# A change to a kernel

A Trainium2 kernel in raw Bass. Each change is traced through the code before it is run; then its result is given, and at the end why.

## The inputs

From the reference program:

~~~python
kernel_name = 'mk_gnn_resnorm_d2_gnn_r32_39a6f3'
~~~

The reference program's inputs, by name, type and shape:

~~~text
x: float32 [10000, 512]
src: int32 [15000]
dst: int32 [15000]
L0_gnn_W_l: float32 [3, 512, 512]
L0_gnn_W_r: float32 [3, 512, 512]
L0_gnn_b: float32 [3, 512]
L0_gnn_ln_g: float32 [3, 512]
L0_gnn_ln_b: float32 [3, 512]
L1_gnn_Wq: float32 [512, 512]
L1_gnn_Wk: float32 [512, 512]
L1_gnn_Wv: float32 [512, 512]
L1_gnn_Wo: float32 [512, 512]
L1_gnn_ln1_g: float32 [512]
L1_gnn_ln1_b: float32 [512]
L1_gnn_ln2_g: float32 [512]
L1_gnn_ln2_b: float32 [512]
L1_gnn_W1: float32 [512, 64]
L1_gnn_b1: float32 [64]
L1_gnn_W2: float32 [64, 512]
L1_gnn_b2: float32 [512]
~~~

## The kernel

This version passes the check below. Parts that the changes do not touch are left out, as marked.

~~~python
import numpy as np
import concourse.bass as bass
from concourse import mybir
from contextlib import ExitStack
F32 = mybir.dt.float32
F32R = mybir.dt.float32r
I32 = mybir.dt.int32
ALU = mybir.AluOpType
ACT = mybir.ActivationFunctionType
AX = mybir.AxisListType
P = 128
D = 512
KC = D // P
NODES, EDGES = 10000, 15000
LAYERS, HEADS, DFF = 3, 8, 64
DK = D // HEADS
TS, CB = 8, 12
CS = 4
CU = CB // CS
TT = max(-(-NODES // (P * TS)), -(-EDGES // (P * CB)))
TILES, CHUNKS = TT * TS, TT * CB
NP, EP = TILES * P, CHUNKS * P
# ... lines 23 to 28 stand in the diff
    late = max(-(-lag // (units * rate)) for _, lag, rate in stages)
    def turn(i, guard):
        for unit in range(units):
            for j in range(max(rate for _, _, rate in stages)):
                for stage, lag, rate in stages:
                    at, item = divmod(unit * rate + j - lag, units * rate)
                    if j >= rate or (guard and not 0 <= i + at < TT):
                        continue
                    stage(i + at if guard or at else i, item)
    for i in range(1 + late):
        turn(i, True)
    with eng.Fori(1 + late, TT) as i:
        turn(i, False)
    for i in range(TT, TT + late):
        turn(i, True)
def wait(eng, semaphore, count):
    if not isinstance(count, int) or count > 0:
        eng.wait_ge(semaphore, count)
def build(nc, t, out):
    ctx = ExitStack()
    with ctx:
        def sem(name):
            return ctx.enter_context(nc.semaphore(name))
# ... lines 52 to 56 left out
        agg = dram("agg", [NP, AW])
# ... lines 58 to 65 left out
        def sb(name, shape, dt=F32):
            size = int(np.prod(shape[1:])) * mybir.dt.size(dt)
            top[0] = -(-top[0] // 32) * 32
            tensor = nc.alloc_sbuf_tensor_at(name, shape, dt, offset=top[0])
            top[0] += size
            return tensor
# ... lines 72 to 100 left out
        E = sb("E", [P, CS, P], F32R)
        O = sb("O", [P, CS, AW])
        lr = sb("lr", [CHUNKS, AW])
        fx = sb("fx", [CHUNKS, AW])
        fy = sb("fy", [CHUNKS, AW])
# ... lines 106 to 108 left out
        zlo = sb("zlo", [P, 2, D], F32R)
        zo = sb("zo", [P, 4, D])
# ... lines 111 to 129 stand in the diff
        whi = sb("whi", [P, 2, KC, D], F32R)
        wlo = sb("wlo", [P, 2, KC, D], F32R)
# ... lines 132 to 145 stand in the diff
        assert top[0] <= weights
# ... lines 147 to 154 stand in the diff
        values_end = top[0]
        top[0] = weights + 4 * KC * D * 2
# ... lines 157 to 186 left out
        d_y = sb("d_y", [P, TS, D])
        d_yt = sb("d_yt", [P, 2, D])
        d_f = sb("d_f", [DFF, 2, P])
# ... lines 190 to 196 left out
        top[0] = weights + 4 * KC * D
        d_s2 = sb("d_s2", [P, 2, D])
        assert top[0] <= weights + 8 * KC * D
        top[0] = weights + 12 * KC * D
        d_s3 = sb("d_s3", [P, 2, D])
# ... lines 202 to 207 stand in the diff
        assert top[0] <= weights + 24 * KC * D
        assert d_end <= weights, (d_end, weights)
# ... lines 210 to 212 left out
        zero = sb("zero", [P, 4, AW])
        assert top[0] <= nc.sbuf_usable_end
        bank = [ctx.enter_context(nc.psum_tensor(f"bank{i}", [P, 512], F32)) for i in range(8)]
        idx_in, tables, zero_set, zeroed, prep = map(sem, ("idx_in", "tables", "zero_set", "zeroed", "prep"))
        src_in, eps_set = sem("src_in"), sem("eps_set")
        pool_go, dve_go = sem("pool_go"), sem("dve_go")
        w_in, w_hi, w_lo = map(sem, ("w_in", "w_hi", "w_lo"))
        r_in = sem("r_in")
        gathered, scattered, lrow_out = ring("gathered", CS), ring("scattered", CS), ring("lrow_out", CS)
        z_in, z_out, zr_in = ring("z_in", 4), ring("z_out", 4), ring("zr_in", 4)
        b_in, z_tp, z_hi, z_lo, z_mm, z_ev, get2_set = map(
            sem, ("b_in", "z_tp", "z_hi", "z_lo", "z_mm", "z_ev", "get2_set"))
        get_set, put_set, hi_done, lo_done, eq_done, summed, out_main, out_extra = map(
            sem, ("get_set", "put_set", "hi_done", "lo_done", "eq_done", "summed", "out_main", "out_extra"))
        lr_in, carried, fix_in, fixed, fix_out = map(sem, ("lr_in", "carried", "fix_in", "fixed", "fix_out"))
        ring8, ring4, store4 = ring("ring8", 8), ring("ring4", 4), ring("store4", 4)
        xr_in = ring("xr_in", 4)
        inv_max, inv_done, an_done, tposed, nhi, nlo, mm_done, h_done = map(
            sem, ("inv_max", "inv_done", "an_done", "tposed", "nhi", "nlo", "mm_done", "h_done"))
        bn, ag, var_d, sd_done, rc, rs_done, nrm, g_mul, g_add, y_done = map(
            sem, ("bn", "ag", "var_d", "sd_done", "rc", "rs_done", "nrm", "g_mul", "g_add", "y_done"))
        h_out, qk_out = ring("h_out", 4), ring("qk_out", 4)
        a_add, q_ev, k_ev = map(sem, ("a_add", "q_ev", "k_ev"))
# ... lines 236 to 242 stand in the diff
            sem, ("s2_done", "s3_done", "o_done", "nrm2", "g_mul2", "g_add2"))
# ... lines 244 to 249 stand in the diff
        R4_D = R4_A + 2 * TT * 32
        ST_V, ST_D = LAYERS * 2 * TT, (LAYERS + 1) * 2 * TT
# ... lines 252 to 255 left out
        def _(eng):
            eng.dma_start(src_i[:, :], t["src_cols"]).then_inc(src_in, 16)
            for tile, name in ((dst_i, "dst_cols"), (nxt_i, "next_cols"), (ends_i, "ends"),
                               (drow, "dst_rows")):
                eng.dma_start(tile[:, :], t[name]).then_inc(idx_in, 16)
# ... lines 261 to 271 stand in the diff
                eng.wait_ge(out_extra, g + 1)
                eng.dma_start(lrows[bass.ds(i * CB + s, 1), :], O[P - 1:P, s % CS, :]).then_inc(lrow_out[s % CS], 16)
            def carries(a):
                for s in range(CS):
# ... lines 276 to 305 stand in the diff
                    eng.dma_start(ain[:, s % 4, :], agg[rows(i, s), :]).then_inc(ring4[s % 4], 16)
                def store(i, s):
                    g = (l * TT + i) * TS + s
                    eng.wait_ge(y_done, g + 1)
                    eng.dma_start(xs[rows(i, s), :], y[:, s % 4, :]).then_inc(store4[s % 4], 16)
                def load_x(i, s):
                    wait(eng, y_done, (l * TT + i) * TS + s - 3)
                    eng.dma_start(xin[:, s % 4, :], x_now[rows(i, s), :]).then_inc(xr_in[s % 4], 16)
                def load_z(i, s):
# ... lines 315 to 328 stand in the diff
                eng.wait_ge(nrm, A0 + i * TS + s + 1)
                eng.dma_start(hs[rows(i, s), :], a_h[:, s % 4, :]).then_inc(h_out[s % 4], 16)
            def a_store_qk(i, s):
                g = i * TS + s
                eng.wait_ge(q_ev, g + 1)
                eng.dma_start(qs[rows(i, s), :], a_q[:, s % 4, :]).then_inc(qk_out[s % 4], 16)
# ... lines 335 to 346 stand in the diff
                eng.dma_start(vs[rows(i, s), :], v_o[:, s % 4, :]).then_inc(store4[s % 4], 16)
            in_turns(eng, TS, [(v_load, 0), (v_store, 10)])
            eng.wait_ge(m_step, 14)
            eng.dma_start(ends_m, m_ce[:, :, :].rearrange("p a h -> p (a h)")).then_inc(ends_out, 16)
            eng.wait_ge(ends_out, 16)
# ... lines 352 to 359 stand in the diff
            carries(3)
# ... lines 361 to 366 stand in the diff
                eng.dma_start(d_a[:, s % 4, :], agg[rows(i, s), :]).then_inc(ring4[s % 4], 16)
            def d_load_h(i, s):
                wait(eng, h_done, A0 + i * TS + s - 3)
# ... lines 370 to 373 left out
            def d_store(i, s):
                eng.wait_ge(o_done, i * TS + s + 1)
                eng.dma_start(out[rows(i, s), :], d_o[:, s % 4, :]).then_inc(store4[s % 4], 16)
            in_turns(eng, TS, [(d_load, 0), (d_load_h, 5), (d_load_again, 16), (d_store, 21)])
            for s in range(4):
                eng.wait_ge(store4[s], 16 * (ST_D + 2 * TT))
        @block.gpsimd
        def _(eng):
            last_row = eng.to_reg(NP - 1)
            eng.memset(zero[:, :, :], 0.0).then_inc(zero_set, 1)
# ... lines 384 to 449 left out
            def a_sums(i, s):
                g = i * TS + s
                eng.wait_ge(ring4[s % 4], R4_A + 32 * (2 * i + s // 4 + 1))
                wait(eng, nrm, A0 + g - 3)
                eng.tensor_tensor(a_sum[:, s % 4, :], a_x3[:, s % 4, :], a_x0[:, s % 4, :], ALU.add).then_inc(a_add, 1)
            in_turns(eng, TS, [(a_sums, 0)])
            for s in range(4):
                eng.wait_ge(qk_out[s], 32 * 2 * TT)
            def gather_kq(i, s):
                g = i * CB + s
                wait(eng, b_mul, g - 3)
                if s % CS == 0:
                    eng.tensor_copy(get_now[:, s:s + CS], src_i[:, bass.ds(g, CS)]).then_inc(get_set, 1)
                    eng.tensor_copy(get_now2[:, s:s + CS], dst_i[:, bass.ds(g, CS)]).then_inc(get2_set, 1)
                    eng.wait_ge(get_set, (LAYERS * TT + i) * CU + s // CS + 1)
                    eng.wait_ge(get2_set, i * CU + s // CS + 1)
                eng.sem_inc(pool_go, 1)
                for tile, row, source in ((b_k, get_now, ks), (b_q, get_now2, qs)):
                    eng.indirect_dma_start(
                        out=tile[:, s % CS, :], out_offset=None, in_=source,
                        in_offset=bass.IndirectOffsetOnAxis(ap=row[:, s:s + 1], axis=0)).then_inc(kq_in[s % CS], 16)
            in_turns(eng, CB, [(gather_kq, 0)])
            for s in range(4):
# ... lines 473 to 479 stand in the diff
                wait(eng, tposed, D0 + g - 1)
                eng.tensor_tensor(d_n[:, s % 2, :].rearrange("p (h d) -> p h d", h=HEADS),
                                  d_a[:, s % 4, 0:D].rearrange("p (h d) -> p h d", h=HEADS),
                                  d_z[:, s % 4, 1, :].unsqueeze(2).broadcast_to([P, HEADS, DK]),
                                  ALU.mult).then_inc(an_done, 1)
# ... lines 485 to 500 stand in the diff
            def segment_sums(a, i, s):
                g = (a * TT + i) * CB + s
                o = s % 2
                eng.wait_ge(eq_done, g + 1)
                eng.wait_ge(hi_done, g + 1)
                wait(eng, out_main, g - 1)
                eng.matmul(bank[o][:, 0:D], E[:, s % CS, :], Ghi[:, s % CS, :], start=True, stop=False)
                eng.wait_ge(lo_done, g + 1)
                eng.matmul(bank[o][:, 0:D], E[:, s % CS, :], Glo[:, s % CS, :], start=False, stop=True)
                wait(eng, out_extra, g - 1)
                if a < 3:
                    last = eng.matmul(bank[2 + o][:, 0:HEADS], E[:, s % CS, :], ones_r[:, 0:HEADS], start=True, stop=True)
                else:
                    c = bass.ds(i * CB + s, 1)
                    eng.matmul(bank[2 + o][:, 0:HEADS], E[:, s % CS, :], ex_hi[:, c, :].rearrange("p c h -> p (c h)"), start=True, stop=False)
                    last = eng.matmul(bank[2 + o][:, 0:HEADS], E[:, s % CS, :], ex_lo[:, c, :].rearrange("p c h -> p (c h)"), start=False, stop=True)
                last.then_inc(summed, 1)
# ... lines 518 to 524 left out
            def transpose4(into, tile):
                for k in range(KC):
                    last = eng.transpose(into[:, k * P:(k + 1) * P], tile[:, k * P:(k + 1) * P], ident[:, :])
                return last
            def product3(into, terms):
                step, steps = 0, len(terms) * KC * 3
                for hi, lo, w in terms:
                    for k in range(KC):
                        b = slice(k * P, (k + 1) * P)
                        for left, right in ((hi, whi), (hi, wlo), (lo, whi)):
                            last = eng.matmul(into, left[:, b], right[:, w, k, :], start=step == 0, stop=step == steps - 1)
                            step += 1
                return last
            for l in range(LAYERS):
                eng.wait_ge(w_hi, 2 * l + 1)
                eng.wait_ge(w_lo, 2 * l + 1)
                def z_transposes(i, s):
# ... lines 542 to 545 left out
                def z_products(i, s):
                    g = (l * TT + i) * TS + s
                    o = s % 2
# ... lines 549 to 555 stand in the diff
                def transposes(i, s):
                    g = (l * TT + i) * TS + s
# ... lines 558 to 560 left out
                    transpose4(bank[2 + o], an[:, o, :]).then_inc(tposed, 1)
                def products(i, s):
# ... lines 563 to 566 left out
                    product3(bank[o][:, :], [(ahi[:, o, :], alo[:, o, :], 0)]).then_inc(mm_done, 1)
                in_turns(eng, TS, [(transposes, 2), (products, 4)])
            eng.wait_ge(w_hi, 2 * LAYERS + 2)
            eng.wait_ge(w_lo, 2 * LAYERS + 2)
# ... lines 571 to 586 left out
            eng.wait_ge(q_ev, TILES)
            def v_transposes(i, s):
# ... lines 589 to 591 left out
                transpose4(bank[s % 2], v_h[:, s, :]).then_inc(v_tp, 1)
            def v_products(i, s):
# ... lines 594 to 596 left out
                product3(bank[2 + s % 2][:, :], [(v_hi[:, s % 2, :], v_lo[:, s % 2, :], 0)]).then_inc(v_mm, 1)
            in_turns(eng, TS, [(v_transposes, 0), (v_products, 2)])
# ... lines 599 to 605 left out
                              ident[0:CHUNKS, 0:CHUNKS]).then_inc(m_pe, 1)
            eng.wait_ge(m_step, 24)
# ... lines 608 to 616 stand in the diff
                eng.wait_ge(an_done, A0 + g + 1)
                transpose4(bank[s % 2], d_n[:, s % 2, :]).then_inc(tposed, 1)
            def d_products(i, s):
                g = i * TS + s
                o = s % 2
                wait(eng, h_done, A0 + g - 1)
                eng.wait_ge(nlo, D0 + g + 1)
                product3(bank[2 + o][:, :], [(d_hi[:, o, :], d_lo[:, o, :], 0)]).then_inc(mm_done, 1)
# ... lines 625 to 631 stand in the diff
                wait(eng, f_r, g)
                eng.wait_ge(f_t, g + 1)
                for k in range(KC):
                    last = eng.matmul(bank[5][0:DFF, 0:P], w1[:, k, :], d_yt[:, s % 2, k * P:(k + 1) * P],
                                      start=k == 0, stop=k == KC - 1)
                last.then_inc(f_1, 1)
            def f_second(i, s):
                g = i * TS + s
                wait(eng, s2_done, g - 1)
                eng.matmul(bank[6 + s % 2][:, :], ones_r[0:1, :], b2_hi[:, :], start=True, stop=False)
# ... lines 642 to 651 stand in the diff
                if a == 3:
                    eng.wait_ge(gx_done, i * CB + s + 1)
                else:
                    eng.wait_ge(gathered[s % CS], 16 * ((a * TT + i) * CU + s // CS + 1))
                wait(eng, summed, g - 3)
                eng.activation(Ghi[:, s % CS, :], (Gx if a == 3 else G)[:, s % CS, :], ACT.Copy).then_inc(hi_done, 1)
            def take_sums(a, i, s):
                g = (a * TT + i) * CB + s
                eng.wait_ge(summed, g + 1)
                wait(eng, scattered[s % CS], 16 * ((a * TT + i) * CU + s // CS))
                wait(eng, lrow_out[s % CS], 16 * ((a * TT + i) * CU + s // CS))
                eng.activation(O[:, s % CS, 0:D], bank[s % 2][:, 0:D], ACT.Copy).then_inc(out_main, 1)
            def deviation(i, s, sems, base, sd_t, mv_t, n):
# ... lines 665 to 681 stand in the diff
                        eng.wait_ge(inv_done, g + 1)
                    eng.wait_ge(ring4[s % 4], 16 * (2 * (l * TT + i) + s // 4 + 1))
                    wait(eng, tposed, g - 1)
                    eng.activation(an[:, s % 2, :], ain[:, s % 4, 0:D], ACT.Copy, scale=inv_n[:, bass.ds(i * TS + s, 1)]).then_inc(an_done, 1)
                def split_nodes(i, s):
# ... lines 687 to 689 left out
                    wait(eng, mm_done, g - 1)
                    eng.activation(ahi[:, o, :], bank[2 + o][:, :], ACT.Copy).then_inc(nhi, 1)
                def normalise(i, s):
# ... lines 693 to 696 left out
                    eng.activation(hn[:, s % 4, :], h[:, o, :], ACT.Identity, bias=sd[:, o, 2:3],
# ... lines 698 to 706 stand in the diff
                wait(eng, tposed, A0 + g - 3)
                wait(eng, h_out[s % 4], 16 * (2 * i + s // 4))
                eng.activation(a_h[:, s % 4, :], a_sum[:, s % 4, :], ACT.Identity, bias=a_sd[:, s % 2, 2:3],
                               scale=a_sd[:, s % 2, 1:2]).then_inc(nrm, 1)
            def a_split(i, s):
                g = A0 + i * TS + s
                eng.wait_ge(tposed, g + 1)
                wait(eng, mm_done, g - 1)
                eng.activation(a_hi[:, s % 2, :], bank[s % 2][:, :], ACT.Copy).then_inc(nhi, 1)
            def take_q(i, s):
                g = i * TS + s
                eng.wait_ge(mm_done, A0 + g + 1)
                wait(eng, qk_out[s % 4], 32 * (2 * i + s // 4))
# ... lines 720 to 727 stand in the diff
                eng.wait_ge(v_tp, g + 1)
                wait(eng, v_mm, g - 1)
                eng.activation(v_hi[:, s % 2, :], bank[s % 2][:, :], ACT.Copy).then_inc(v_hid, 1)
            def v_finish(i, s):
                eng.wait_ge(v_mm, i * TS + s + 1)
                wait(eng, store4[s % 4], 16 * (ST_V + 2 * i + s // 4))
                eng.activation(v_o[:, s % 4, :], bank[2 + s % 2][:, :], ACT.Copy).then_inc(v_out, 1)
            in_turns(eng, TS, [(v_split, 1), (v_finish, 3)])
            eng.wait_ge(m_step, 24)
            eng.activation(ex[:, :, :], e_all[:, :, :], ACT.Exp, scale=1.0 / DK ** 0.5).then_inc(m_act, 1)
# ... lines 738 to 747 stand in the diff
                wait(eng, mm_done, g - 1)
                eng.activation(d_hi[:, s % 2, :], bank[s % 2][:, :], ACT.Copy).then_inc(nhi, 1)
            def d_norm1(i, s):
# ... lines 751 to 753 left out
                eng.activation(d_y[:, s, :], d_s1[:, s % 2, :], ACT.Identity, bias=d_sd[:, s % 2, 2:3],
                               scale=d_sd[:, s % 2, 1:2]).then_inc(nrm, 1)
            def f_take(i, s):
# ... lines 757 to 759 left out
                eng.activation(d_yt[:, s % 2, :], bank[4][:, :], ACT.Copy).then_inc(f_t, 1)
            def f_relu(i, s):
# ... lines 762 to 768 stand in the diff
                wait(eng, s3_done, g - 3)
                eng.activation(d_n2[:, s % 4, :], d_s2[:, s % 2, :], ACT.Identity, bias=d_sd[:, 2 + s % 2, 2:3],
                               scale=d_sd[:, 2 + s % 2, 1:2]).then_inc(nrm2, 1)
            def d_norm3(i, s):
                g = i * TS + s
                eng.wait_ge(ln3[5], g + 1)
# ... lines 775 to 781 stand in the diff
                (lambda i, s: deviation(i, s, ln2, 0, d_sd, d_mv, 2 + s % 2), 13),
                (lambda i, s: deviation(i, s, ln3, 0, d_sd, d_mv, 4 + s % 2), 16)])
        @block.vector
        def _(eng):
# ... lines 786 to 791 left out
            eng.scalar_tensor_tensor(out=put_i[:, :], in0=same[:, :], scalar=float(SKIP), in1=dst_f[:, :],
                                     op0=ALU.mult, op1=ALU.add).then_inc(tables, 1)
# ... lines 794 to 796 left out
            eng.scalar_tensor_tensor(out=fixt[:, 1:2], in0=fixt[:, 1:2], scalar=-1.0, in1=fixt[:, 0:1],
                                     op0=ALU.add, op1=ALU.mult).then_inc(m_step, 1)
            eng.wait_ge(m_step, 3)
            eng.tensor_scalar(fixt[:, 0:1], fixt[:, 1:2], float(SKIP), float(SKIP), ALU.mult, ALU.add).then_inc(m_step, 1)
            eng.wait_ge(m_step, 4)
            eng.tensor_tensor(fix_i[:, :], fixt[:, 0:1], ends_f[:, 0:1], ALU.add).then_inc(tables, 1)
            eng.tensor_scalar(carry_m[:, :], first_bc[:, :], ends_f[:, 1:2], None, ALU.is_equal).then_inc(tables, 1)
# ... lines 804 to 813 stand in the diff
                wait(eng, summed, g - 3)
                eng.tensor_scalar(E[:, s % CS, :], dst_bc[:, bass.ds(c * P, P)], dst_f[:, bass.ds(c, 1)], None,
                                  ALU.is_equal).then_inc(eq_done, 1)
            def weigh(i, s):
                c = i * CB + s
                eng.wait_ge(gathered[s % CS], 16 * ((3 * TT + i) * CU + s // CS + 1))
                wait(eng, lo_done, 3 * CHUNKS + c - 3)
                eng.tensor_tensor(Gx[:, s % CS, :].rearrange("p (h d) -> p h d", h=HEADS),
                                  G[:, s % CS, :].rearrange("p (h d) -> p h d", h=HEADS),
                                  ex[:, bass.ds(c, 1), :].rearrange("p c h -> p (c h)").unsqueeze(2).broadcast_to([P, HEADS, DK]),
                                  ALU.mult).then_inc(gx_done, 1)
            def split_lo(a, i, s):
                g = (a * TT + i) * CB + s
                eng.wait_ge(hi_done, g + 1)
                eng.tensor_tensor(Glo[:, s % CS, :], (Gx if a == 3 else G)[:, s % CS, :], Ghi[:, s % CS, :].bitcast(F32),
                                  ALU.subtract).then_inc(lo_done, 1)
            def take_extra(a, i, s):
                g = (a * TT + i) * CB + s
                eng.wait_ge(summed, g + 1)
                wait(eng, scattered[s % CS], 16 * ((a * TT + i) * CU + s // CS))
                wait(eng, lrow_out[s % CS], 16 * ((a * TT + i) * CU + s // CS))
                eng.tensor_copy(O[:, s % CS, D:AW], bank[2 + s % 2][:, 0:HEADS]).then_inc(out_extra, 1)
            def fix(a):
                eng.wait_ge(fix_in, 16 * (a + 1))
                eng.wait_ge(carried, 2 * (a + 1))
                eng.tensor_tensor(fy[:, 0:D], fx[:, 0:D], bank[0][0:CHUNKS, 0:D], ALU.add).then_inc(fixed, 1)
                eng.tensor_tensor(fy[:, D:AW], fx[:, D:AW], bank[2][0:CHUNKS, 0:HEADS], ALU.add).then_inc(fixed, 1)
            def norm_steps(base, sems, tile, st_t, mv_t, sd_t):
# ... lines 842 to 850 left out
                def shift(i, s):
                    eng.wait_ge(sems[4], base + i * TS + s + 1)
# ... lines 853 to 859 stand in the diff
                def z_take(i, s):
                    g = (l * TT + i) * TS + s
# ... lines 862 to 873 stand in the diff
                    eng.wait_ge(ring4[s % 4], 16 * (2 * i + s // 4 + 1))
# ... lines 875 to 879 left out
                def split_nodes_lo(i, s):
# ... lines 881 to 883 left out
                    eng.tensor_tensor(alo[:, o, :], bank[2 + o][:, :], ahi[:, o, :].bitcast(F32), ALU.subtract).then_inc(nlo, 1)
                def add_right(i, s):
                    g = (l * TT + i) * TS + s
                    o = s % 2
                    eng.wait_ge(mm_done, g + 1)
                    eng.wait_ge(zr_in[s % 4], 16 * (2 * (l * TT + i) + s // 4 + 1))
                    wait(eng, nrm, g - 1)
                    eng.tensor_tensor(h[:, o, :], bank[o][:, :], zin[:, s % 4, :], ALU.add).then_inc(h_done, 1)
                moments, mean_variance, invert, shift = norm_steps(
                    l * TILES, ln1, lambda s: h[:, s % 2, :], lambda s: st[:, s % 2, :],
# ... lines 894 to 897 left out
                def residual(i, s):
                    g = (l * TT + i) * TS + s
                    eng.wait_ge(g_add, g + 1)
                    eng.wait_ge(xr_in[s % 4], 16 * (2 * (l * TT + i) + s // 4 + 1))
                    wait(eng, store4[s % 4], 16 * (2 * (l * TT + i) + s // 4))
                    eng.scalar_tensor_tensor(out=y[:, s % 4, :], in0=hn[:, s % 4, :], scalar=0.0, in1=xin[:, s % 4, :],
# ... lines 904 to 910 stand in the diff
            def a_moments(i, s):
                eng.wait_ge(a_add, i * TS + s + 1)
                moments(i, s)
            def a_split_lo(i, s):
                g = A0 + i * TS + s
                eng.wait_ge(nhi, g + 1)
                eng.tensor_tensor(a_lo[:, s % 2, :], bank[s % 2][:, :], a_hi[:, s % 2, :].bitcast(F32), ALU.subtract).then_inc(nlo, 1)
            def take_k(i, s):
                g = i * TS + s
                eng.wait_ge(mm_done, A0 + g + 1)
                wait(eng, qk_out[s % 4], 32 * (2 * i + s // 4))
                eng.tensor_copy(a_k[:, s % 4, :], bank[4 + s % 2][:, :]).then_inc(k_ev, 1)
            in_turns(eng, TS, [(invert, 2), (take_k, 6), (shift, 2), (a_moments, 1), (mean_variance, 1), (a_split_lo, 4)])
            def score(i, s):
# ... lines 925 to 929 left out
                eng.tensor_reduce(e_all[:, bass.ds(g, 1), :].rearrange("p c h -> p (c h)"),
                                  b_kq[:, s % 2, :].rearrange("p (h d) -> p h d", h=HEADS), AX.X, ALU.add).then_inc(b_red, 1)
# ... lines 932 to 962 left out
            for k, mask in enumerate((m_prev, m_next)):
                eng.tensor_tensor(m_ends[:, :, k], m_ends[:, :, k], mask[:, :].unsqueeze(2).broadcast_to([CHUNKS, CHUNKS, HEADS]),
                                  ALU.add).then_inc(m_step, 1)
# ... lines 966 to 968 left out
            for k, mask in enumerate((m_first, m_last)):
                eng.tensor_tensor(m_t[:, :, :], mask[:, :].unsqueeze(1).broadcast_to([CHUNKS, HEADS, P]),
                                  m_c[:, k, :].unsqueeze(2).broadcast_to([CHUNKS, HEADS, P]), ALU.add).then_inc(m_step, 1)
# ... lines 972 to 975 left out
            for k in range(2):
                half = e_all[:, :, 4 * k:4 * k + 4].rearrange("p c h -> p h c")
                eng.tensor_tensor(half, half, bank[6 + k][:, 0:4 * CHUNKS].rearrange("p (h c) -> p h c", h=4), ALU.subtract).then_inc(m_step, 1)
            eng.wait_ge(m_act, 2)
            eng.tensor_tensor(ex_lo[:, :, :], ex[:, :, :], ex_hi[:, :, :].bitcast(F32), ALU.subtract).then_inc(ex_split, 1)
# ... lines 981 to 989 stand in the diff
                eng.wait_ge(ring4[s % 4], R4_D + 16 * (2 * i + s // 4 + 1))
                eng.tensor_scalar(d_z[:, s % 4, 0, :], d_a[:, s % 4, D:AW], 1e-30, None, ALU.max).then_inc(inv_max, 1)
                eng.wait_ge(inv_max, g + 1)
                eng.reciprocal(d_z[:, s % 4, 1, :], d_z[:, s % 4, 0, :]).then_inc(inv_done, 1)
            def d_split_lo(i, s):
                eng.wait_ge(nhi, D0 + i * TS + s + 1)
                eng.tensor_tensor(d_lo[:, s % 2, :], bank[s % 2][:, :], d_hi[:, s % 2, :].bitcast(F32), ALU.subtract).then_inc(nlo, 1)
            def add1(i, s):
                g = i * TS + s
                o = s % 2
                eng.wait_ge(mm_done, D0 + g + 1)
                eng.wait_ge(xr_in[s % 4], 16 * (XR_D + 2 * i + s // 4 + 1))
                wait(eng, nrm, D0 + g - 1)
                eng.tensor_tensor(d_s1[:, o, :], bank[2 + o][:, :], d_h[:, s % 4, :], ALU.add).then_inc(h_done, 1)
            def add2(i, s):
# ... lines 1005 to 1008 left out
                eng.tensor_tensor(d_s2[:, o, :], bank[6 + o][:, :], d_y[:, s, :], ALU.add).then_inc(s2_done, 1)
# ... lines 1010 to 1040 left out
def kernel(**inputs):
# ... lines 1042 to 1050 left out
    around = np.full(EP + 2, -1, np.int32)
    around[1:-1] = dst
    first = np.arange(CHUNKS) * P
    last = first + P - 1
    arrays = {
        "x": x,
        "src_cols": np.ascontiguousarray(src.reshape(CHUNKS, P).T),
        "dst_cols": np.ascontiguousarray(dst.reshape(CHUNKS, P).T),
        "next_cols": np.ascontiguousarray(around[2:].reshape(CHUNKS, P).T),
        "dst_rows": dst.reshape(CHUNKS, P),
        "dst_row": dst.reshape(1, EP),
        "first_row": np.ascontiguousarray(dst[first]).reshape(1, CHUNKS),
        "last_row": np.ascontiguousarray(dst[last]).reshape(1, CHUNKS),
# ... lines 1064 to 1069 stand in the diff
        arrays[name] = np.ascontiguousarray(a[name])
    for name in _ROWS:
        arrays[name] = np.ascontiguousarray(a[name]).reshape(1, D)
# ... lines 1073 to 1078 left out
    return np.ascontiguousarray(r.results[0]["out"][:NODES])
~~~

## The check

Each version is built for the chip and then run in the instruction-level simulator with its race detector on. The run must end, and the outputs must be finite and agree with the reference within bounds. A version can fail by a data race, a semaphore race, a deadlock, NaN or inf, wrong values, a read of memory that it has not written, or a refusal by the build. The simulator fills memory that was never written with NaN and refuses most reads of bytes that still belong to an earlier tile.

## Change 1, to the kernel above

~~~diff
--- before.py
+++ after.py
@@ -23,6 +23,7 @@
 AW = D + HEADS
 SKIP = 1 << 15
 EPS = 1e-5
+AHEAD0 = 2 * CB + 3
 FAR = 1.0e38
 def in_turns(eng, units, stages):
     stages = [(stage, lag, rate[0] if rate else 1) for stage, lag, *rate in stages]
@@ -111,19 +112,19 @@
         weights = shared + 66 * 1024
         assert top[0] <= weights
         top[0] = shared
+        y = sb("y", [P, 4, D])
+        hn = sb("hn", [P, 4, D])
         xin = sb("xin", [P, 4, D])
+        h = sb("h", [P, 2, D])
+        an = sb("an", [P, 2, D])
+        ahi = sb("ahi", [P, 2, D], F32R)
+        alo = sb("alo", [P, 2, D], F32R)
         ain = sb("ain", [P, 4, AW])
         zin = sb("zin", [P, 4, D])
         inv = sb("inv", [P, 2])
-        an = sb("an", [P, 2, D])
-        ahi = sb("ahi", [P, 2, D], F32R)
-        alo = sb("alo", [P, 2, D], F32R)
-        h = sb("h", [P, 2, D])
         st = sb("st", [P, 2, 6])
         mv = sb("mv", [P, 2, 2])
         sd = sb("sd", [P, 2, 3])
-        hn = sb("hn", [P, 4, D])
-        y = sb("y", [P, 4, D])
         assert top[0] <= weights, top
         top[0] = weights
         wraw = sb("wraw", [P, 2, KC, D])
@@ -132,14 +133,14 @@
         rows_bc = sb("rows_bc", [P, 5, D])
         rows_end = top[0]
         top[0] = shared
+        a_q = sb("a_q", [P, 4, D])
+        a_k = sb("a_k", [P, 4, D])
         a_x3 = sb("a_x3", [P, 4, D])
         a_x0 = sb("a_x0", [P, 4, D])
         a_sum = sb("a_sum", [P, 4, D])
         a_h = sb("a_h", [P, 4, D])
         a_hi = sb("a_hi", [P, 2, D], F32R)
         a_lo = sb("a_lo", [P, 2, D], F32R)
-        a_q = sb("a_q", [P, 4, D])
-        a_k = sb("a_k", [P, 4, D])
         a_st = sb("a_st", [P, 2, 6])
         a_mv = sb("a_mv", [P, 2, 2])
         a_sd = sb("a_sd", [P, 2, 3])
@@ -147,8 +148,8 @@
         top[0] = shared
         b_k = sb("b_k", [P, CS, D])
         b_q = sb("b_q", [P, CS, D])
+        v_h = sb("v_h", [P, TS, D])
         b_kq = sb("b_kq", [P, 2, D])
-        v_h = sb("v_h", [P, TS, D])
         v_hi = sb("v_hi", [P, 2, D], F32R)
         v_lo = sb("v_lo", [P, 2, D], F32R)
         v_o = sb("v_o", [P, 4, D])
@@ -202,6 +203,8 @@
         w1 = sb("w1", [P, KC, DFF])
         w2 = sb("w2", [DFF, D])
         b1c = sb("b1c", [DFF, 1])
+        b1s = sb("b1s", [DFF, 1])
+        ln1_b = sb("ln1_b", [P, KC])
         assert top[0] <= weights + 16 * KC * D
         top[0] = weights + 20 * KC * D
         d_o = sb("d_o", [P, 4, D])
@@ -236,7 +239,7 @@
         kq_in = ring("kq_in", CS)
         v_tp, v_hid, v_lod, v_mm, v_out, b_mul, b_red = map(sem, ("v_tp", "v_hid", "v_lod", "v_mm", "v_out", "b_mul", "b_red"))
         m_step, m_pe, m_act, ends_out, ends_in = map(sem, ("m_step", "m_pe", "m_act", "ends_out", "ends_in"))
-        gx_done, ex_split, b2_split = sem("gx_done"), sem("ex_split"), sem("b2_split")
+        gx_done, ex_split, b2_split, b1_mm, b1_sum = map(sem, ("gx_done", "ex_split", "b2_split", "b1_mm", "b1_sum"))
         h2_in = ring("h2_in", 4)
         f_tp, f_t, f_1, f_r, f_2 = map(sem, ("f_tp", "f_t", "f_1", "f_r", "f_2"))
         s2_done, s3_done, o_done, nrm2, g_mul2, g_add2 = map(
@@ -244,6 +247,8 @@
         ln2 = [sem(f"ln2_{n}") for n in ("bn", "ag", "var", "sd", "rc", "rs")]
         ln3 = [sem(f"ln3_{n}") for n in ("bn", "ag", "var", "sd", "rc", "rs")]
         ln1 = [bn, ag, var_d, sd_done, rc, rs_done]
+        def ahead(l):
+            return 3 if l else AHEAD0
         A0, D0 = LAYERS * TILES, (LAYERS + 1) * TILES
         XR_D = LAYERS * 2 * TT
         R4_A = LAYERS * 2 * TT * 16
@@ -261,11 +266,6 @@
             eng.dma_start(first_bc[:, :], t["first_row"].broadcast_to([CHUNKS, CHUNKS])).then_inc(idx_in, 16)
             eng.dma_start(last_bc[:, :], t["last_row"].broadcast_to([CHUNKS, CHUNKS])).then_inc(idx_in, 16)
             eng.dma_start(dst_bc[:, :], t["dst_row"].broadcast_to([P, EP])).then_inc(idx_in, 16)
-            eng.wait_ge(zero_set, 1)
-            agg_flat = agg.rearrange("(p r) w -> p (r w)", p=P)
-            for r in range(TILES // CS):
-                eng.dma_start(agg_flat[:, r * CS * AW:(r + 1) * CS * AW],
-                              zero[:, :, :].rearrange("p s w -> p (s w)")).then_inc(zeroed, 16)
             def save_last_row(a, i, s):
                 g = (a * TT + i) * CB + s
                 eng.wait_ge(out_main, g + 1)
@@ -276,30 +276,35 @@
                     eng.wait_ge(lrow_out[s], 16 * CU * TT * (a + 1))
                 eng.dma_start(lr[:, :], lrows).then_inc(lr_in, 16)
                 eng.wait_ge(fix_out, 16 * (a + 1))
-            def load_right(l):
-                eng.dma_start(wraw[:, 1], t["L0_WrT"][l].rearrange("(k p) n -> p k n", p=P)).then_inc(b_in, 16)
-                eng.dma_start(rows_bc[:, 0], t["L0_gnn_b"][l:l + 1, :].broadcast_to([P, D])).then_inc(b_in, 16)
-            load_right(0)
+            second = [t["L0_WrT"][l] for l in range(LAYERS)] + [t["L1_gnn_Wk"]]
+            first = [t["L0_WlT"][l] for l in range(LAYERS)] + [t["L1_gnn_Wq"]]
+            def load_weights(half, source):
+                eng.dma_start(wraw[:, half], source.rearrange("(k p) n -> p k n", p=P)).then_inc(w_in, 16)
+            load_weights(1, second[0])
+            load_weights(0, first[0])
             for l in range(LAYERS):
                 x_now = t["x"] if l == 0 else xs
-                wait(eng, mm_done, l * TILES)
-                eng.dma_start(wraw[:, 0], t["L0_WlT"][l].rearrange("(k p) n -> p k n", p=P)).then_inc(w_in, 16)
+                eng.dma_start(rows_bc[:, 0], t["L0_gnn_b"][l:l + 1, :].broadcast_to([P, D])).then_inc(b_in, 16)
                 wait(eng, y_done, l * TILES)
                 for k, name in ((1, "L0_gnn_ln_g"), (2, "L0_gnn_ln_b")):
                     eng.dma_start(rows_bc[:, k], t[name][l:l + 1, :].broadcast_to([P, D])).then_inc(r_in, 16)
+                eng.wait_ge(w_lo, 2 * l + 1)
+                load_weights(1, second[l + 1])
                 def z_load(i, s):
                     g = (l * TT + i) * TS + s
                     wait(eng, z_tp, g - 3)
+                    if l:
+                        eng.wait_ge(store4[s % 4], 16 * (2 * ((l - 1) * TT + i) + s // 4 + 1))
                     eng.dma_start(zx[:, s % 4, :], x_now[rows(i, s), :]).then_inc(z_in[s % 4], 16)
                 def z_store(i, s):
                     eng.wait_ge(z_ev, (l * TT + i) * TS + s + 1)
                     eng.dma_start(zs[rows(i, s), :], zo[:, s % 4, :]).then_inc(z_out[s % 4], 16)
-                in_turns(eng, 4, [(lambda i, s: save_last_row(l, i, s), 6, 3), (z_load, 0, 2), (z_store, 7, 2)])
+                in_turns(eng, 4, [(lambda i, s: save_last_row(l, i, s), 6 + ahead(l), 3), (z_load, 0, 2), (z_store, 7, 2)])
                 carries(l)
                 for s in range(4):
                     eng.wait_ge(z_out[s], 16 * 2 * TT * (l + 1))
-                if l < LAYERS - 1:
-                    load_right(l + 1)
+                eng.wait_ge(w_lo, 2 * l + 2)
+                load_weights(0, first[l + 1])
                 def load(i, s):
                     g = (l * TT + i) * TS + s
                     wait(eng, an_done, g - 3)
@@ -315,14 +320,13 @@
                     wait(eng, h_done, (l * TT + i) * TS + s - 3)
                     eng.dma_start(zin[:, s % 4, :], zs[rows(i, s), :]).then_inc(zr_in[s % 4], 16)
                 in_turns(eng, TS, [(load, 0), (load_z, 5), (load_x, 8), (store, 12)])
-                for s in range(4):
-                    eng.wait_ge(store4[s], 16 * 2 * TT * (l + 1))
-            eng.wait_ge(mm_done, A0)
-            for k, name in enumerate(("L1_gnn_Wq", "L1_gnn_Wk")):
-                eng.dma_start(wraw[:, k], t[name].rearrange("(k p) n -> p k n", p=P)).then_inc(w_in, 16)
+            eng.wait_ge(w_lo, 2 * LAYERS + 2)
+            load_weights(0, t["L1_gnn_Wv"])
+            load_weights(1, t["L1_gnn_Wo"])
             def a_load(i, s):
                 g = i * TS + s
                 wait(eng, a_add, g - 3)
+                eng.wait_ge(store4[s % 4], 16 * (2 * ((LAYERS - 1) * TT + i) + s // 4 + 1))
                 eng.dma_start(a_x3[:, s % 4, :], xs[rows(i, s), :]).then_inc(ring4[s % 4], 16)
                 eng.dma_start(a_x0[:, s % 4, :], t["x"][rows(i, s), :]).then_inc(ring4[s % 4], 16)
             def a_store_h(i, s):
@@ -335,12 +339,9 @@
                 eng.wait_ge(k_ev, g + 1)
                 eng.dma_start(ks[rows(i, s), :], a_k[:, s % 4, :]).then_inc(qk_out[s % 4], 16)
             in_turns(eng, TS, [(a_load, 0), (a_store_h, 6), (a_store_qk, 11)])
-            for s in range(4):
-                eng.wait_ge(qk_out[s], 32 * 2 * TT)
-                eng.wait_ge(h_out[s], 16 * 2 * TT)
-            eng.dma_start(wraw[:, 0], t["L1_gnn_Wv"].rearrange("(k p) n -> p k n", p=P)).then_inc(w_in, 16)
             def v_load(i, s):
                 wait(eng, v_tp, i * TS + s - 7)
+                eng.wait_ge(h_out[s % 4], 16 * (2 * i + s // 4 + 1))
                 eng.dma_start(v_h[:, s, :], hs[rows(i, s), :]).then_inc(ring8[s], 16)
             def v_store(i, s):
                 eng.wait_ge(v_out, i * TS + s + 1)
@@ -352,8 +353,6 @@
             eng.dma_start(m_ends[:, :, :, :].rearrange("p c a h -> p (c a h)"),
                           ends_m.rearrange("c w -> (c w)").unsqueeze(0).broadcast_to([CHUNKS, 2 * CHUNKS * HEADS])
                           ).then_inc(ends_in, 16)
-            eng.wait_ge(v_mm, TILES)
-            eng.dma_start(wraw[:, 0], t["L1_gnn_Wo"].rearrange("(k p) n -> p k n", p=P)).then_inc(w_in, 16)
             for k, name in enumerate(("L1_gnn_ln1_g", "L1_gnn_ln1_b", "L1_gnn_ln2_g", "L1_gnn_ln2_b", "L1_gnn_b2")):
                 eng.dma_start(rows_bc[:, k], t[name].broadcast_to([P, D])).then_inc(r_in, 16)
             in_turns(eng, CB, [(lambda i, s: save_last_row(3, i, s), 0)])
@@ -361,6 +360,7 @@
             eng.dma_start(w1[:, :, :], t["L1_gnn_W1"].rearrange("(k p) n -> p k n", p=P)).then_inc(r_in, 16)
             eng.dma_start(w2[:, :], t["L1_gnn_W2"]).then_inc(r_in, 16)
             eng.dma_start(b1c[:, :], t["b1_col"]).then_inc(r_in, 16)
+            eng.dma_start(ln1_b[:, :], t["ln1_b_cols"]).then_inc(r_in, 16)
             def d_load(i, s):
                 g = i * TS + s
                 wait(eng, an_done, A0 + g - 3)
@@ -473,7 +473,7 @@
                 eng.wait_ge(store4[s], 16 * (ST_V + 2 * TT))
             eng.wait_ge(b_mul, CHUNKS)
             aggregate(3, vs)
-            eng.wait_ge(r_in, 16 * (2 * LAYERS + 8))
+            eng.wait_ge(r_in, 16 * (2 * LAYERS + 9))
             def attention(i, s):
                 g = i * TS + s
                 eng.wait_ge(inv_done, TILES + g + 1)
@@ -485,16 +485,13 @@
             def gain1(i, s):
                 eng.wait_ge(nrm, D0 + i * TS + s + 1)
                 eng.tensor_tensor(d_y[:, s, :], d_y[:, s, :], rows_bc[:, 0, :], ALU.mult).then_inc(g_mul, 1)
-            def offset1(i, s):
-                eng.wait_ge(g_mul, A0 + i * TS + s + 1)
-                eng.tensor_tensor(d_y[:, s, :], d_y[:, s, :], rows_bc[:, 1, :], ALU.add).then_inc(g_add, 1)
             def gain2(i, s):
                 eng.wait_ge(nrm2, i * TS + s + 1)
                 eng.tensor_tensor(d_n2[:, s % 4, :], d_n2[:, s % 4, :], rows_bc[:, 2, :], ALU.mult).then_inc(g_mul2, 1)
             def offset2(i, s):
                 eng.wait_ge(g_mul2, i * TS + s + 1)
                 eng.tensor_tensor(d_n2[:, s % 4, :], d_n2[:, s % 4, :], rows_bc[:, 3, :], ALU.add).then_inc(g_add2, 1)
-            in_turns(eng, TS, [(gain1, 7), (gain2, 15), (offset1, 7), (offset2, 15), (attention, 1)])
+            in_turns(eng, TS, [(gain1, 7), (gain2, 15), (attention, 1), (offset2, 15)])
         @block.tensor
         def _(eng):
             eng.wait_ge(prep, 5)
@@ -549,7 +546,7 @@
                     wait(eng, z_ev, g - 1)
                     eng.wait_ge(z_lo, g + 1)
                     product3(bank[6 + o][:, :], [(zhi[:, o, :], zlo[:, o, :], 1)]).then_inc(z_mm, 1)
-                in_turns(eng, 4, [(lambda i, s: segment_sums(l, i, s), 1, 3), (z_transposes, 0, 2), (z_products, 2, 2)])
+                in_turns(eng, 4, [(lambda i, s: segment_sums(l, i, s), 1 + ahead(l), 3), (z_transposes, 0, 2), (z_products, 2, 2)])
                 carry(l)
                 eng.wait_ge(w_hi, 2 * l + 2)
                 eng.wait_ge(w_lo, 2 * l + 2)
@@ -608,9 +605,12 @@
             eng.wait_ge(ex_split, 1)
             in_turns(eng, CB, [(lambda i, s: segment_sums(3, i, s), 0)])
             carry(3)
+            eng.wait_ge(r_in, 16 * (2 * LAYERS + 9))
+            for k in range(KC):
+                last = eng.matmul(bank[5][0:DFF, 0:1], w1[:, k, :], ln1_b[:, k:k + 1], start=k == 0, stop=k == KC - 1)
+            last.then_inc(b1_mm, 1)
             eng.wait_ge(w_hi, 2 * LAYERS + 4)
             eng.wait_ge(w_lo, 2 * LAYERS + 4)
-            eng.wait_ge(r_in, 16 * (2 * LAYERS + 8))
             def d_transposes(i, s):
                 g = i * TS + s
                 wait(eng, nlo, D0 + g - 1)
@@ -625,7 +625,7 @@
             def f_transposes(i, s):
                 g = i * TS + s
                 wait(eng, f_t, g)
-                eng.wait_ge(g_add, A0 + g + 1)
+                eng.wait_ge(g_mul, A0 + g + 1)
                 transpose4(bank[4], d_y[:, s, :]).then_inc(f_tp, 1)
             def f_first(i, s):
                 g = i * TS + s
@@ -642,10 +642,16 @@
                 eng.matmul(bank[6 + s % 2][:, :], ones_r[0:1, :], b2_lo[:, :], start=False, stop=False)
                 eng.wait_ge(f_r, g + 1)
                 eng.matmul(bank[6 + s % 2][:, :], d_f[:, s % 2, :], w2[:, :], start=False, stop=True).then_inc(f_2, 1)
-            eng.wait_ge(b2_split, 2)
+            eng.wait_ge(b2_split, 3)
+            eng.wait_ge(b1_sum, 1)
             in_turns(eng, TS, [(f_second, 12), (d_transposes, 2), (d_products, 4), (f_first, 10), (f_transposes, 8)])
         @block.scalar
         def _(eng):
+            eng.wait_ge(zero_set, 1)
+            agg_flat = agg.rearrange("(p r) w -> p (r w)", p=P)
+            for r in range(TILES // CS):
+                eng.dma_start(agg_flat[:, r * CS * AW:(r + 1) * CS * AW],
+                              zero[:, :, :].rearrange("p s w -> p (s w)")).then_inc(zeroed, 16)
             eng.wait_ge(eps_set, 1)
             def split_hi(a, i, s):
                 g = (a * TT + i) * CB + s
@@ -665,17 +671,20 @@
                 eng.wait_ge(sems[1], base + i * TS + s + 1)
                 eng.activation(sd_t[:, n, 0:1], mv_t[:, n, 1:2], ACT.Sqrt, bias=eps[:, 0:1]).then_inc(sems[3], 1)
             for l in range(LAYERS):
-                eng.wait_ge(b_in, 32 * (l + 1))
-                eng.activation(whi[:, 1], wraw[:, 1], ACT.Copy).then_inc(w_hi, 1)
+                if l == 0:
+                    eng.wait_ge(w_in, 32)
+                    eng.activation(whi[:, 1], wraw[:, 1], ACT.Copy).then_inc(w_hi, 1)
                 def z_split(i, s):
                     g = (l * TT + i) * TS + s
                     eng.wait_ge(z_tp, g + 1)
                     wait(eng, z_mm, g - 1)
                     eng.activation(zhi[:, s % 2, :], bank[4 + s % 2][:, :], ACT.Copy).then_inc(z_hi, 1)
-                in_turns(eng, 4, [(lambda i, s: split_hi(l, i, s), 0, 3), (z_split, 1, 2),
-                                  (lambda i, s: take_sums(l, i, s), 2, 3)])
-                eng.wait_ge(w_in, 16 * (l + 1))
+                in_turns(eng, 4, [(lambda i, s: split_hi(l, i, s), ahead(l), 3), (z_split, 1, 2),
+                                  (lambda i, s: take_sums(l, i, s), 2 + ahead(l), 3)])
+                eng.wait_ge(w_in, 16 * (2 * l + 3))
                 eng.activation(whi[:, 0], wraw[:, 0], ACT.Copy).then_inc(w_hi, 1)
+                eng.wait_ge(z_mm, TILES * (l + 1))
+                eng.activation(whi[:, 1], wraw[:, 1], ACT.Copy).then_inc(w_hi, 1)
                 def mean(i, s):
                     g = (l * TT + i) * TS + s
                     if l == 0:
@@ -698,9 +707,9 @@
                                    scale=sd[:, o, 1:2]).then_inc(nrm, 1)
                 in_turns(eng, TS, [(split_nodes, 3), (mean, 1), (normalise, 6),
                                    (lambda i, s: deviation(i, s, ln1, l * TILES, sd, mv, s % 2), 5)])
-            eng.wait_ge(w_in, 16 * (LAYERS + 2))
-            for w in range(2):
-                eng.activation(whi[:, w], wraw[:, w], ACT.Copy).then_inc(w_hi, 1)
+            eng.wait_ge(w_in, 16 * (2 * LAYERS + 2))
+            eng.wait_ge(mm_done, A0)
+            eng.activation(whi[:, 0], wraw[:, 0], ACT.Copy).then_inc(w_hi, 1)
             def a_normalise(i, s):
                 g = i * TS + s
                 eng.wait_ge(rs_done, A0 + g + 1)
@@ -720,8 +729,10 @@
                 eng.activation(a_q[:, s % 4, :], bank[2 + s % 2][:, :], ACT.Copy).then_inc(q_ev, 1)
             in_turns(eng, TS, [(a_split, 4), (take_q, 6), (a_normalise, 2),
                                    (lambda i, s: deviation(i, s, ln1, A0, a_sd, a_mv, s % 2), 1)])
-            eng.wait_ge(w_in, 16 * (LAYERS + 3))
+            eng.wait_ge(w_in, 16 * (2 * LAYERS + 4))
             eng.wait_ge(mm_done, D0)
+            for s in range(4):
+                eng.wait_ge(h_out[s], 16 * 2 * TT)
             eng.activation(whi[:, 0], wraw[:, 0], ACT.Copy).then_inc(w_hi, 1)
             def v_split(i, s):
                 g = i * TS + s
@@ -738,10 +749,9 @@
             eng.wait_ge(m_act, 1)
             eng.activation(ex_hi[:, :, :], ex[:, :, :], ACT.Copy).then_inc(m_act, 1)
             in_turns(eng, CB, [(lambda i, s: split_hi(3, i, s), 0), (lambda i, s: take_sums(3, i, s), 2 - 1)])
-            eng.wait_ge(w_in, 16 * (LAYERS + 4))
             eng.wait_ge(fix_out, 16 * 4)
-            eng.wait_ge(r_in, 16 * (2 * LAYERS + 8))
-            eng.activation(whi[:, 0], wraw[:, 0], ACT.Copy).then_inc(w_hi, 1)
+            eng.wait_ge(r_in, 16 * (2 * LAYERS + 9))
+            eng.activation(whi[:, 0], wraw[:, 1], ACT.Copy).then_inc(w_hi, 1)
             def d_split(i, s):
                 g = D0 + i * TS + s
                 eng.wait_ge(tposed, g + 1)
@@ -762,7 +772,7 @@
                 g = i * TS + s
                 eng.wait_ge(f_1, g + 1)
                 wait(eng, f_2, g - 1)
-                eng.activation(d_f[:, s % 2, :], bank[5][0:DFF, 0:P], ACT.Relu, bias=b1c[:, 0:1]).then_inc(f_r, 1)
+                eng.activation(d_f[:, s % 2, :], bank[5][0:DFF, 0:P], ACT.Relu, bias=b1s[:, 0:1]).then_inc(f_r, 1)
             def d_norm2(i, s):
                 g = i * TS + s
                 eng.wait_ge(ln2[5], g + 1)
@@ -775,7 +785,9 @@
                 wait(eng, store4[s % 4], 16 * (ST_D + 2 * i + s // 4))
                 eng.activation(d_o[:, s % 4, :], d_s3[:, s % 2, :], ACT.Identity, bias=d_sd[:, 4 + s % 2, 2:3],
                                scale=d_sd[:, 4 + s % 2, 1:2]).then_inc(o_done, 1)
+            eng.wait_ge(b2_split, 1)
             eng.activation(b2_hi[:, :], rows_bc[0:1, 4, :], ACT.Copy).then_inc(b2_split, 1)
+            eng.wait_ge(b1_sum, 1)
             in_turns(eng, TS, [
                 (f_take, 9), (f_relu, 11), (d_split, 3), (d_norm1, 6), (d_norm2, 14), (d_norm3, 17),
                 (lambda i, s: deviation(i, s, ln1, D0, d_sd, d_mv, s % 2), 5),
@@ -804,10 +816,10 @@
             eng.tensor_scalar(back_m[:, :], last_bc[:, :], ends_f[:, 0:1], None, ALU.is_equal).then_inc(tables, 1)
             eng.wait_ge(prep, 3)
             eng.tensor_copy(ones_r[:, :], onesf[:, :]).then_inc(m_step, 1)
-            def weights_lo(n, halves):
+            def weights_lo(n, halves, source=None):
                 for k, w in enumerate(halves):
                     eng.wait_ge(w_hi, n + k + 1)
-                    eng.tensor_tensor(wlo[:, w], wraw[:, w], whi[:, w].bitcast(F32), ALU.subtract).then_inc(w_lo, 1)
+                    eng.tensor_tensor(wlo[:, w], wraw[:, w if source is None else source], whi[:, w].bitcast(F32), ALU.subtract).then_inc(w_lo, 1)
             def equal_edges(a, i, s):
                 g = (a * TT + i) * CB + s
                 c = i * CB + s
@@ -853,7 +865,8 @@
                     eng.tensor_scalar(sd_t(s)[:, 2:3], mv_t(s)[:, 0:1], sd_t(s)[:, 1:2], -1.0, ALU.mult, ALU.mult).then_inc(sems[5], 1)
                 return moments, mean_variance, invert, shift
             for l in range(LAYERS):
-                weights_lo(2 * l, (1,))
+                if l == 0:
+                    weights_lo(0, (1,))
                 def z_split_lo(i, s):
                     eng.wait_ge(z_hi, (l * TT + i) * TS + s + 1)
                     eng.tensor_tensor(zlo[:, s % 2, :], bank[4 + s % 2][:, :], zhi[:, s % 2, :].bitcast(F32), ALU.subtract).then_inc(z_lo, 1)
@@ -862,12 +875,13 @@
                     eng.wait_ge(z_mm, g + 1)
                     wait(eng, z_out[s % 4], 16 * (2 * (l * TT + i) + s // 4))
                     eng.tensor_tensor(zo[:, s % 4, :], bank[6 + s % 2][:, :], rows_bc[:, 0, :], ALU.add).then_inc(z_ev, 1)
-                eng.wait_ge(b_in, 32 * (l + 1))
-                in_turns(eng, 4, [(lambda i, s: equal_edges(l, i, s), 0, 3), (z_take, 3, 2),
-                                  (lambda i, s: split_lo(l, i, s), 0, 3), (lambda i, s: take_extra(l, i, s), 2, 3),
+                eng.wait_ge(b_in, 16 * (l + 1))
+                in_turns(eng, 4, [(lambda i, s: equal_edges(l, i, s), ahead(l), 3), (z_take, 3, 2),
+                                  (lambda i, s: split_lo(l, i, s), ahead(l), 3),
+                                  (lambda i, s: take_extra(l, i, s), 2 + ahead(l), 3),
                                   (z_split_lo, 1, 2)])
+                weights_lo(2 * l + 1, (0, 1))
                 fix(l)
-                weights_lo(2 * l + 1, (0,))
                 eng.wait_ge(r_in, 16 * 2 * (l + 1))
                 def inverse_count(i, s):
                     g = i * TS + s
@@ -904,7 +918,7 @@
                                              op0=ALU.max, op1=ALU.add).then_inc(y_done, 1)
                 in_turns(eng, TS, [(invert, 6), (add_right, 5), (shift, 6), (moments_of_sum, 5), (residual, 8)]
                          + [(inverse_count, 0)] * (l == 0) + [(mean_variance, 5), (split_nodes_lo, 3)])
-            weights_lo(2 * LAYERS, (0, 1))
+            weights_lo(2 * LAYERS + 1, (0,))
             moments, mean_variance, invert, shift = norm_steps(
                 A0, ln1, lambda s: a_sum[:, s % 4, :], lambda s: a_st[:, s % 2, :],
                 lambda s: a_mv[:, s % 2, :], lambda s: a_sd[:, s % 2, :])
@@ -981,9 +995,12 @@
             in_turns(eng, CB, [(weigh, 0), (lambda i, s: equal_edges(3, i, s), 1), (lambda i, s: split_lo(3, i, s), 1),
                                (lambda i, s: take_extra(3, i, s), 2)])
             fix(3)
-            eng.wait_ge(r_in, 16 * (2 * LAYERS + 8))
-            weights_lo(2 * LAYERS + 3, (0,))
-            eng.wait_ge(b2_split, 1)
+            eng.wait_ge(r_in, 16 * (2 * LAYERS + 9))
+            eng.tensor_tensor(rows_bc[0:1, 4, :], rows_bc[0:1, 4, :], rows_bc[0:1, 1, :], ALU.add).then_inc(b2_split, 1)
+            eng.wait_ge(b1_mm, 1)
+            eng.tensor_tensor(b1s[:, :], b1c[:, :], bank[5][0:DFF, 0:1], ALU.add).then_inc(b1_sum, 1)
+            weights_lo(2 * LAYERS + 3, (0,), 1)
+            eng.wait_ge(b2_split, 2)
             eng.tensor_tensor(b2_lo[:, :], rows_bc[0:1, 4, :], b2_hi[:, :].bitcast(F32), ALU.subtract).then_inc(b2_split, 1)
             def inverse_weight(i, s):
                 g = TILES + i * TS + s
@@ -1064,6 +1081,7 @@
         "ends": np.ascontiguousarray(np.stack([dst[first], dst[last], around[first], around[last + 2]], 1)),
         "L0_WlT": np.ascontiguousarray(a["L0_gnn_W_l"].transpose(0, 2, 1)),
         "L0_WrT": np.ascontiguousarray(a["L0_gnn_W_r"].transpose(0, 2, 1)),
+        "ln1_b_cols": np.ascontiguousarray(a["L1_gnn_ln1_b"].reshape(KC, P).T),
         "b1_col": np.ascontiguousarray(a["L1_gnn_b1"]).reshape(DFF, 1),
     }
     for name in _SAME:
~~~

### Trace

1. The diff, hunk by hunk.
   - `AHEAD0 = 2*CB+3` = 27. It delays the segment stages of layer 0.
   - Shared SBUF is reordered: `y`, `hn` come first in the layer set, `a_q`, `a_k` first in the L1 set, and `v_h` precedes `b_kq`.
   - `b1s`, `ln1_b` are added after `b1c`; semaphores `b1_mm`, `b1_sum` and the function `ahead(l)` are added.
   - Zeroing of `agg` moves from the sync queue to the scalar queue.
   - Weight loads run ahead on `w_in`; `b_in` becomes 16 per layer.
   - Full `store4`, `qk_out`, `h_out` waits on sync go; per-tile waits appear in `z_load`, `a_load`, `v_load`.
   - `offset1` goes; its bias is folded into `b1s` and into row 4 of `rows_bc`.
   - `Wo` is taken from `wraw[:, 1]`; `r_in` total becomes +9.

2. Lags. NODES gives ceil(10000/1024) = 10 and EDGES gives ceil(15000/1536) = 10, so TT = 10. With 4 units at rate 3 a turn holds 12 items. Sync's lag 33 gives late = 3, as do tensor's 28 and vector's 29. `Fori(4, 10)` then reaches i−3 = 1 at its first trip, and turns 10 to 12 are guarded. The relative lags (split 27, sums 28, take 29, save 33) match the old 0, 1, 2, 6. Closed.

3. Weight counters. Layer 0: two loads give `w_in` 32, and scalar waits 32, so either completion order is harmless. `w_hi` 1, `w_lo` 1. Sync waits `w_lo` 1 and loads `wraw[1]` (48).
   - After its turns scalar waits 16·3 = 48 and writes `whi[0]` (`w_hi` 2); after `z_mm` 80 it writes `whi[1]` (3). Vector follows with `w_lo` 2, 3.
   - Sync's next load (64) needs `w_lo` 2, which follows the wait for 48. The count is unambiguous.
   - Layer 1: loads 80 and 96, wait 80, `w_hi` 4, 5. Layer 2: loads 112 and 128, wait 112, `w_hi` 6, 7.
   - L1: wait 128 and `mm_done` A0, then `w_hi` 8; tensor's `2 * LAYERS + 2` is 8. Wv, Wo reach 160, equal to `16 * (2 * LAYERS + 4)`. Wo is `w_hi` 10, equal to `2 * LAYERS + 4`.
   Closed by these numbers.

4. Can the weight waits form a cycle? Vector's `weights_lo(2 * l + 1, (0, 1))` precedes `fix(l)`. It needs scalar's `z_mm` wait, which needs tensor's z products, issued before `carry(l)`. The `wraw[1]` load was issued before sync's turns, so nothing waits on `fix`. `wlo[1]` is overwritten only after `w_hi` 2l+3, hence after every z product. No cycle.

5. Zeroing. Scalar waits `zero_set`, then issues 80/4 = 20 DMAs, each +16 on `zeroed`. The destination and count are unchanged. The consumer of `zeroed` is in omitted lines.

6. Folded bias. The FFN input loses ln1_b; `b1s` adds the product of W1 and ln1_b, and row 4 adds ln1_b to b2, which restores the residual.
   - `r_in`: 6 + 5 rows + w1, w2, b1c, ln1_b = 6 + 9.
   - The matmul writes `bank[5][0:64, 0:1]` from F32 operands, with start at k = 0. VectorE reads one PSUM input at partition 0, which is legal.
   - `f_first` reuses bank 5 only after tensor's `b1_sum` wait.
   - `b2_split` runs 1 (vector add), 2 (scalar hi), 3 (vector lo), each waited for in turn. `f_transposes` now waits for `g_mul`, which gain1 increments.
   - Space: 4096 + 1024 + 2048 + three small slots stays under 8192.
   - add2's waits are omitted, so a leftover `g_add` wait there cannot be judged.
   Values agree.

7. Wo kept in `wraw[1]`, weights + 8192 to 16384. `d_s2` starts there, but vector writes it in add2, after its own `weights_lo(..., 1)`, which waits for scalar's read. The values-phase buffers restart at weights + 4·KC·D·2, above `wraw`. Closed as far as printed.

8. Layer boundary without the full `store4` wait. `z_load` in layer l reads `xs` tile (i, s) after `store4[s % 4]` reaches `16 * (2 * ((l - 1) * TT + i) + s // 4 + 1)`, exactly that tile's store. `load_x` comes later on sync, so it is covered. The gather's own wait is omitted.

9. L0 to L1 aliasing, in KiB from `shared`. Old: `y` 0–8, `hn` 8–16, `xin` 16–24, `h` 24–28, `an` 28–32, `ahi`/`alo` 32–40, `ain` from 40. New: `a_q` 0–8, `a_k` 8–16, `a_x3` 16–24, `a_x0` 24–32, `a_sum` 32–40, `a_h` 40–48.
   - `xin`, `h`, `an`, `ahi`, `alo`: every reader is done once sync has seen `y_done` for all tiles.
   - `hn` is read by residual, which is also done once sync has seen `y_done` for all tiles, and overwritten by `take_k`, whose `mm_done` wait leads back to sync's later `a_load`.
   - `y` is read by the store DMAs `eng.dma_start(xs[rows(i, s), :], y[:, s % 4, :])`. Which wait holds back `a_q`?

10. Slot 0 of `y`. The last store is layer 2, tile (9, 4), which takes `store4[0]` to 16·60 = 960. `take_q(0, 0)` writes `a_q[:, 0, :]`, the same bytes.
    - Its waits are `mm_done` A0 + 1 and `qk_out[0]` at 0, which is skipped.
    - The chain back is a product, `a_normalise`, `a_sums` on `ring4`, then `a_load(0, 0)`. That load waits for `store4[0]` at 16·(2·20 + 0 + 1) = 656.
    - Residual's last wait on this slot is 16·59 = 944.
    - Sync asks for 960 only at `a_load(9, 4)`, tile 76, while tile 0's `take_q` needs nothing from it.
    So no printed semaphore wait orders the final read of each `y` slot before scalar's write. The removed loop `eng.wait_ge(store4[s], 16 * 2 * TT * (l + 1))` supplied that order.

11. Does the queue itself order it? The store and `a_load(0, 0)` share sync's queue. On the DMA page the Trainium skill says that, within one queue of one engine, a later completion means an earlier descriptor has finished reading but not writing, and that the ordering an author has is the completion semaphore. On silicon the bytes are probably read in time. A detector that needs a semaphore path gets none from these lines. An omitted pool-engine wait for the final `store4` count before `a_sums` would close it, but none is printed.

12. L1 to values. `v_h` 16–32 covers `a_x3`/`a_x0`, all read before the last `k_ev` that sync awaited. `v_lo` and `v_o` cover `a_h`; scalar now waits for all `h_out` before `whi[0]`, which precedes every `v_hid`. `b_k`/`b_q` cover `a_q`/`a_k`; the pool engine waits for all `qk_out`. Closed. This transition keeps the explicit full wait that step 10 lacks in the printed lines.

13. Weighing. Counters, lags, folded bias and other aliases hold. The one open place is the last four `y` stores against the first `a_q` writes, ordered in the printed lines only by queue behaviour. The forecast is a reported data race there, with real doubt because of the queue's read order and the omitted pool-engine lines.

Verdict before the run: it fails with a data race (chance of passing: 46 in 100).

### Result

The version passed the check.

## Why change 1 passed

A near version deadlocked:

~~~text
DeadlockException: Deadlock detected!
simulate(): machine quiescent with 17 timeline(s) still parked — deadlock:
  core 0 I-14308: parked on SemWait { wait: SyncWait { sync_type: semaphore, id: 111, ant_name: Some("w_lo"), wait_mode: sem_ge_imm, wait_value: Some(10), wait_reg: None }, receive_overhead_ns: 12 }
  core 0 I-19190: parked on SemWait { wait: SyncWait { sync_type: semaphore, id: 226, ant_name: Some("b1_sum"), wait_mode: sem_ge_imm, wait_value: Some(1), wait_reg: None }, receive_overhead_ns: 4 }
[cut]
~~~

From that version to this one:

~~~diff
--- before.py
+++ after.py
@@ -606,7 +606,10 @@
             in_turns(eng, CB, [(lambda i, s: segment_sums(3, i, s), 0)])
             carry(3)
+            eng.wait_ge(r_in, 16 * (2 * LAYERS + 9))
+            for k in range(KC):
+                last = eng.matmul(bank[5][0:DFF, 0:1], w1[:, k, :], ln1_b[:, k:k + 1], start=k == 0, stop=k == KC - 1)
+            last.then_inc(b1_mm, 1)
             eng.wait_ge(w_hi, 2 * LAYERS + 4)
             eng.wait_ge(w_lo, 2 * LAYERS + 4)
-            eng.wait_ge(r_in, 16 * (2 * LAYERS + 9))
             def d_transposes(i, s):
                 g = i * TS + s
@@ -640,7 +643,4 @@
                 eng.wait_ge(f_r, g + 1)
                 eng.matmul(bank[6 + s % 2][:, :], d_f[:, s % 2, :], w2[:, :], start=False, stop=True).then_inc(f_2, 1)
-            for k in range(KC):
-                last = eng.matmul(bank[5][0:DFF, 0:1], w1[:, k, :], ln1_b[:, k:k + 1], start=k == 0, stop=k == KC - 1)
-            last.then_inc(b1_mm, 1)
             eng.wait_ge(b2_split, 3)
             eng.wait_ge(b1_sum, 1)
~~~

The tightest place is the new chain through `b1_sum`. VectorE runs `eng.wait_ge(b1_mm, 1)` and the `b1s` add before `weights_lo(2 * LAYERS + 3, (0,), 1)`, and that call makes the tenth `w_lo` increment. TensorE must therefore issue the `b1_mm` matmuls before it waits for `w_lo` 10. It does: the `r_in` wait and the `bank[5][0:DFF, 0:1]` matmuls stand directly after `carry(3)`, ahead of `eng.wait_ge(w_lo, 2 * LAYERS + 4)`.

In the near version they stood after that wait. Its message shows I-14308 parked on `w_lo` 10, likely TensorE, and I-19190 parked on `b1_sum` 1, likely ScalarE. VectorE's wait on `b1_mm` closes the cycle; that entry is not among those shown. The deciding rule comes from the code: a stream stops at its wait, so an increment that the awaited count depends on must be issued earlier.

The matmuls read only `w1` and `ln1_b`, which the `r_in` wait covers. VectorE makes `b2_split` 1 before its `b1_mm` wait, so ScalarE's first `b2_split` wait cannot join a cycle.

The `y`/`a_q` overlap also raised no report. Why the detector accepts it is likely queue read order or an omitted pool-engine wait for the final `store4` count; no message states it.

On a chip. No chip run of this version is shown, and a pass in the simulator leaves that open.

The trace in hindsight. Step 6 was incomplete rather than false. It named `b1_sum` and the three `b2_split` counts and closed with "Values agree", but never named `b1_mm` or put TensorE's `w_lo` wait beside VectorE's order: `b1_mm` wait, then `weights_lo`. Step 4 tested only the layer loop for a cycle. Reading the three streams after `carry(3)` and `fix(3)` would have shown the critical order.

Steps 10, 11 and 13 made the false forecast. The counts 656, 944 and 960 are right, but step 11, which cited the queue's read order, still held that the printed lines give a detector no semaphore path, and step 13 forecast a race on that ground. The Trainium skill's DMA page says a later completion on one queue of one SDMA engine means earlier reads there are finished. The `y` stores and `a_load(0, 0)` share sync's queue. Both have 128 partitions, so by that page k = 16 with the same split. `a_sums` waits for the full `ring4` count before the chain to `take_q`. That orders the reads of `y` before the overwrite; the writes to `xs` have their own `store4` waits.

To carry over. When a change adds a cross-engine result such as `b1_sum`, write each engine's waits and increments in issue order and check that no producer stands behind a wait that its own consumer satisfies only after its wait for that producer. For a buffer reused after a DMA read it, check whether a later full completion on the same queue and engines already proves that read finished.
